# Second-phase reload of the hw2 table into w_all: one DMA split into per-part DMAs, with reordered block prefetch and per-part waits

A Trainium2 kernel in raw Bass, reviewed for correctness before it was run.

## The reference

~~~python
import numpy as np
import jax
import jax.numpy as jnp
def _softmax(x, axis=-1):
    return jax.nn.softmax(x, axis=axis)
def _gelu(x):
    return jax.nn.gelu(x, approximate=True)
def _silu(x):
    return jax.nn.silu(x)
def _sigmoid(x):
    return jax.nn.sigmoid(x)
def _layernorm(x, axis=-1, eps=1e-5):
    m = jnp.mean(x, axis=axis, keepdims=True)
    v = jnp.var(x, axis=axis, keepdims=True)
    return (x - m) / jnp.sqrt(v + eps)
def _scatter_add(tgt, idx, src, axis=0):
    return tgt.at[idx].add(src)
def _segment_sum(src, seg, n):
    return jax.ops.segment_sum(src, seg, n)
kernel_name = 'mk_adj_preln_d1_adj_128_6d1711'
def setup_inputs(seed: int = 0):
    np.random.seed(seed)
    _w = jnp.asarray
    def _rec_inputs():
        import jax
        import jax.numpy as jnp
        _gk = jax.random.key(seed)
        x = -9.806e-05 + 1 * jax.random.normal(jax.random.fold_in(_gk, 1), (8192, 128), jnp.float32)
        _w = (1.0 + jnp.arange(8192, dtype=jnp.float32)) ** -0.5
        _w = _w / _w.mean()
        _pij = jnp.clip(0.000488281 * _w[:, None] * _w[None, :], 0.0, 1.0)
        _a = jax.random.uniform(jax.random.fold_in(_gk, 2), (8192, 8192)) < _pij
        _a = jnp.logical_or(_a, jnp.eye(8192, dtype=bool))
        _af = _a.astype(jnp.float32)
        _af = _af * jax.random.uniform(jax.random.fold_in(_gk, 3), (8192, 8192), jnp.float32, 0.05, 1)
        adj = _af
        return x, adj
    x, adj = _rec_inputs()
    def _L0_gnn_setup():
        import jax, jax.numpy as jnp
        import numpy as np
        def _lap_mul(A, x):
            d = 1.0 / jnp.sqrt(jnp.sum(A, axis=-1))
            return d[:, None] * (A @ (d[:, None] * x))
        key = jax.random.key(seed)
        k1, k2, k3, k4, k5, k6 = jax.random.split(key, 6)
        N, D_IN, D_OUT = (4096, 128, 128)
        x = jax.random.normal(k1, (N, D_IN), dtype=jnp.float32)
        A = jax.random.uniform(k2, (N, N), dtype=jnp.float32)
        s1 = 1.0 / np.sqrt(D_IN)
        W1 = jax.random.uniform(k3, (D_IN, D_OUT), minval=-s1, maxval=s1, dtype=jnp.float32)
        b1 = jax.random.uniform(k4, (D_OUT,), minval=-s1, maxval=s1, dtype=jnp.float32)
        W2 = jax.random.uniform(k5, (D_IN, D_OUT), minval=-s1, maxval=s1, dtype=jnp.float32)
        b2 = jax.random.uniform(k6, (D_OUT,), minval=-s1, maxval=s1, dtype=jnp.float32)
        return {'x': x, 'A': A, 'W1': W1, 'b1': b1, 'W2': W2, 'b2': b2, 'sigma': 1, 'k': 4}
    _L0_gnn_all = _L0_gnn_setup()
    _L0_gnn_in = {k: v for k, v in _L0_gnn_all.items() if k in ('W1', 'b1', 'W2', 'b2', )}
    del _L0_gnn_all
    return {
        "x": x,
        "adj": adj,
        "L0_gnn_W1": _L0_gnn_in["W1"],
        "L0_gnn_b1": _L0_gnn_in["b1"],
        "L0_gnn_W2": _L0_gnn_in["W2"],
        "L0_gnn_b2": _L0_gnn_in["b2"],
    }
def reference(x, adj, L0_gnn_W1, L0_gnn_b1, L0_gnn_W2, L0_gnn_b2):
    import jax
    import jax.numpy as jnp
    def _L0_gnn_ref(x, A, W1, b1, W2, b2, sigma, k):
        import jax, jax.numpy as jnp
        import numpy as np
        def _lap_mul(A, x):
            d = 1.0 / jnp.sqrt(jnp.sum(A, axis=-1))
            return d[:, None] * (A @ (d[:, None] * x))
        z = _lap_mul(A, x) @ W1 + b1
        z = jax.nn.leaky_relu(z, negative_slope=0.1)
        sq = jnp.sum(z * z, axis=-1)
        d2 = sq[:, None] + sq[None, :] - 2.0 * (z @ z.T)
        d2 = jnp.maximum(d2, 0.0)
        S = jnp.sqrt(d2 + 1e-10)
        S = jnp.exp(-S / (2.0 * sigma))
        order = jnp.argsort(-S, axis=-1)
        ranks = jnp.argsort(order, axis=-1)
        S = jnp.where(ranks < k, S, 0.0)
        A2 = S + A
        out = _lap_mul(A2, x) @ W2 + b2
        return out
    h = jnp.maximum(_layernorm(x, axis=-1), 0.0)
    x = x + _L0_gnn_ref(h, adj, L0_gnn_W1, L0_gnn_b1, L0_gnn_W2, L0_gnn_b2, 1, 4)
    return x
_drawn_inputs = setup_inputs
def setup_inputs(seed=0):
    import zlib
    import numpy as np
    out = dict(_drawn_inputs(seed))
    spreads = {}
    factors = {}
    for name, (base, spread) in spreads.items():
        noise = np.random.default_rng([zlib.crc32(name.encode()), seed]).standard_normal(out[name].shape)
        drawn = base * np.exp(spread * noise) if base else spread * noise
        out[name] = jnp.asarray(drawn.astype(out[name].dtype))
    for name, factor in factors.items():
        out[name] = (out[name] * factor).astype(out[name].dtype)
    return out
~~~

## The kernel before

This version passed the check below.

Parts that the change does not touch are left out, as marked.

~~~python
from contextlib import ExitStack
import concourse.bass as bass
import concourse.mybir as mybir
import numpy as np
P = 128
N = 8192
D = 128
TILES = N // P
SLAB = 512
SLABS = N // SLAB
QT = SLAB // P
QUADS = TILES // QT
GROUPS = 8
SPG = SLABS // GROUPS
QPG = QUADS // GROUPS
PREPS = 4
PREP_SLABS = PREPS
PREP_TILES = TILES // PREPS
BATCHES = QUADS // PREPS
PREP_FIRST = 2
PARTS = 4
PART_QUADS = QUADS // PARTS
PART_TILES = TILES // PARTS
RING = 4
BLOCK = QT * SLAB
HALVES = 2
HALF = BLOCK // HALVES
HIGHS = 4
TOPK = 4
PADT = 2
CHUNKS = (((4, False, True), (3, True, False), (4, False, True), (3, True, False), (2, False, False)),
          ((3, True, True), (4, False, True), (3, True, False), (4, False, False), (2, True, False)))
NCHUNKS = len(CHUNKS[0])
CLAMPS = 2
assert all(sum(c[0] for c in cs) == SLABS and sum(c[2] for c in cs) == CLAMPS for cs in CHUNKS)
EARLY = PART_TILES + 4
EARLY_SLABS = (TILES - EARLY) // QT
LAST_QUADS = QUADS - PART_QUADS
EPS_LN = 1e-5
EPS_DIST = 1e-10
SLOPE = 0.1
def build(nc, x, at_blocks, w1, b1, w2, b2, out, w_table, hw2_table, partials):
    f32, f32r, bf16, u32 = mybir.dt.float32, mybir.dt.float32r, mybir.dt.bfloat16, mybir.dt.uint32
    ALU = mybir.AluOpType
    ACT = mybir.ActivationFunctionType
    AX = mybir.AxisListType
    ds = bass.ds
    x_tiles = x.rearrange("(t p) d -> p t d", p=P)
    out_tiles = out.rearrange("(t p) d -> p t d", p=P)
    hw2_tiles = hw2_table.rearrange("(t p) d -> p t d", p=P)
    w_tiles = w_table.rearrange("(t p) d -> p t d", p=P)
    def known(g):
# ... lines 53 to 69 left out
    ADDS = QUADS - 1
    GATHERS = QT * TOPK
    CONSTANTS = 12
    ADD_CREDIT = RING
    MULT_CREDIT = RING
    HALF_CREDIT = HALVES * RING
    TURN = 1
    ctx = ExitStack()
    with ctx:
        def sb(name, shape, dt=f32):
            return ctx.enter_context(nc.sbuf_tensor(name, shape, dt))
        def sem(name):
            return ctx.enter_context(nc.semaphore(name))
# ... lines 83 to 108 left out
        row0 = at(r3, "row0", [P, N])
        w_all = at(r3, "w_all", [P, TILES, D])
        r4 = room(4 * N)
        y_hi = at(r4, "y_hi", [P, TILES, D], f32r)
# ... lines 113 to 119 left out
        part_in = at(r4 + 18432, "part_in", [P, SLAB])
        part_late = at(r4 + 20480, "part_late", [P, (SLABS - EARLY_SLABS) * SLAB])
        rows = [row0, row1]
        r5 = room(4 * RING * BLOCK)
# ... lines 124 to 126 left out
        a_hi = at(ra, "a_hi", [P, HIGHS, HALF], f32r)
        w_first = at(ra, "w_first", [P, PART_TILES, D])
        part_out = at(ra + 8192, "part_out", [P, SLAB])
        nsq = sb("nsq", [P, N], bf16)
# ... lines 131 to 170 left out
        psum = ctx.enter_context(nc.psum_tensor("psum", [P, 8 * SLAB], f32))
# ... lines 172 to 198 left out
        hw2_stored = sem("hw2_stored")
        hw2_loaded = sem("hw2_loaded")
        folded = sem("folded")
        rowsum_ps = sem("rowsum_ps")
# ... lines 203 to 248 left out
        oT_made = sem("oT_made")
        oT_ps = sem("oT_ps")
        xs_loaded = sem("xs_loaded")
        mix_step = sem("mix_step")
        outs_made = sem("outs_made")
        out_stored = sem("out_stored")
        waits_passed = sem("waits_passed")
        def wait_alone(eng, signal, value):
            eng.wait_ge(signal, value)
            eng.sem_inc(waits_passed, 1)
        def split2(k):
            return k, 16 * ((READS1 + k) // RING + 1), k % RING, k
        def early(slab, pos):
            return (slab * PART_QUADS + (READS2 + pos),
                    slab * (16 * PART_QUADS // RING) + 16 * ((READS1 + READS2 + pos) // RING + 1), pos % RING)
        def split3(slab, pos):
            return (slab * LAST_QUADS + (READS2 + READS3 + pos),
                    slab * (16 * LAST_QUADS // RING) + 16 * ((READS1 + READS2 + READS3 + pos) // RING + 1),
                    pos % RING, slab * LAST_QUADS + (READS2 + pos))
        def arrived(eng, this):
            eng.wait_ge(block_loaded[this[2]], this[1])
        def arrived1(eng, slab, pos):
            eng.wait_ge(block_loaded[pos % RING], slab * (16 * QUADS // RING) + 16 * (pos // RING + 1))
        def products_done(eng, count):
            eng.wait_ge(halves, count * HALVES + HALF_CREDIT)
        def each_tile(eng, tile):
            with eng.Fori(0, PART_TILES // 2 + 1) as pair:
                for u in range(2):
                    tile(lambda k, c=0, u=u: pair * (2 * k) + (u * k + c), u)
            for t in range(PART_TILES + 2, EARLY):
                tile(lambda k, c=0, t=t: t * k + c, t % 2, single=t)
            with eng.Fori(0, EARLY_SLABS) as slab:
                for q in range(QT):
                    tile(lambda k, c=0, q=q: slab * (QT * k) + ((EARLY + q) * k + c), q % 2, slab=slab, q=q)
        block = ctx.enter_context(nc.Block())
        @block.sync
        def _(sp):
            sp.dma_start(xn[:, 0:PREP_TILES, :], x_tiles[:, 0:PREP_TILES, :]).then_inc(x_loaded, 16)
            sp.dma_start(w12[:, 0, :], w1).then_inc(small_loaded, 16)
            sp.dma_start(w12[:, 1, :], w2).then_inc(small_loaded, 16)
            sp.dma_start(b1c[:, :], b1.rearrange("(p a) -> p a", a=1)).then_inc(small_loaded, 16)
            sp.wait_ge(row0_clear, 1)
            sp.dma_start(b2row[0:1, :], b2.rearrange("(a d) -> a d", a=1)).then_inc(small_loaded, 16)
            def load(slab, q, slot):
                sp.dma_start(ring[:, slot, :], at_blocks[slab, q, :, :]).then_inc(block_loaded[slot], 16)
            for g in range(GROUPS):
                with sp.Fori(SPG * g, SPG * (g + 1)) as slab:
                    for pos in range(QUADS):
                        if pos < RING:
                            wait_alone(sp, added, slab * ADDS + (ADD_CREDIT + pos - 3))
                        else:
                            wait_alone(sp, added, slab * ADDS + (ADD_CREDIT + max(pos - RING, 1)))
                        if g and pos < RING:
                            later, later_before = (known(h) - mults_through(h, pos + QUADS - RING)
                                                   for h in (g, g - 1))
                            wait_alone(sp, multiplied, (slab - SPG * g) * (known(g) - later + later_before)
                                       + (MULT_CREDIT + mults_before(g) - later_before))
                        elif g and order1(g)[pos - RING][1]:
                            wait_alone(sp, multiplied, (slab - SPG * g) * known(g)
                                       + (MULT_CREDIT + mults_before(g) + mults_through(g, pos - RING)))
                        load(slab, order1(g)[pos][0], pos % RING)
            def slot_free(this):
                wait_alone(sp, halves, this[0] * HALVES + (HALF_CREDIT - HALVES * (RING - 1)))
            sp.wait_ge(added, ADD_CREDIT + SLABS * ADDS)
            for k, (slab, q) in enumerate(blocks2):
                if k < RING:
                    sp.wait_ge(multiplied, MULT_CREDIT + MULTS1 - known(GROUPS - 1)
                               + mults_through(GROUPS - 1, k + QUADS - RING))
                else:
                    sp.wait_ge(halves, (k - RING + 1) * HALVES + HALF_CREDIT)
                load(slab, q, k % RING)
            def reload(slab, pos):
                slot_free(split3(slab, pos))
                load(slab, PART_QUADS + pos, pos % RING)
            def load_early(slab):
                for pos in range(PART_QUADS):
                    slot_free(early(slab, pos))
                    load(slab, pos, pos)
            def store_w(part):
                sp.wait_ge(w_made, part + 1)
                t = slice(part * PART_TILES, (part + 1) * PART_TILES)
                sp.dma_start(w_tiles[:, t, :], w_all[:, t, :] if part else w_first[:, :, :]).then_inc(w_stored, 16)
            def load_x(slab):
                sp.dma_start(xs[:, :].rearrange("p (c d) -> p c d", d=D),
                             x_tiles[:, ds(slab * QT, QT), :]).then_inc(xs_loaded, 16)
            def store_out(slab):
                sp.dma_start(out_tiles[:, ds(slab * QT, QT), :],
                             outs[:, :].rearrange("p (c d) -> p c d", d=D)).then_inc(out_stored, 16)
            def load_part(slab):
                sp.dma_start(part_in[:, :], partials[:, ds(slab * SLAB, SLAB)]).then_inc(part_loaded, 16)
            def store_part(slab):
                wait_alone(sp, part_saved, slab + (1 + TURN))
                sp.dma_start(partials[:, ds(slab * SLAB, SLAB)], part_out[:, :]).then_inc(part_stored, 16)
            load_early(0)
            sp.wait_ge(hw2_stored, 16 * PREPS)
            sp.dma_start(w_first[:, :, :], hw2_tiles[:, 0:PART_TILES, :]).then_inc(hw2_loaded, 16)
            store_w(0)
            with sp.Fori(1, EARLY_SLABS + 1) as slab:
                load_early(slab)
                store_part(slab - 1)
            load_early(EARLY_SLABS + 1)
            sp.wait_ge(row_free, 2 + TILES - 1)
            sp.dma_start(w_all[:, PART_TILES:, :], hw2_tiles[:, PART_TILES:, :]).then_inc(hw2_loaded, 16)
            with sp.Fori(EARLY_SLABS + 2, SLABS - 1) as slab:
                load_early(slab)
            for part in range(1, PARTS):
                store_w(part)
            load_early(SLABS - 1)
            for pos in range(LAST_QUADS):
                reload(0, pos)
                if pos == RING:
                    sp.wait_ge(part_saved, SLABS + TURN)
                    sp.dma_start(partials[:, EARLY_SLABS * SLAB:], part_late[:, :]).then_inc(part_stored, 16)
            sp.wait_ge(part_stored, 16 * (EARLY_SLABS + 1 + TURN))
            load_part(0)
            for pos in range(LAST_QUADS):
                reload(1, pos)
                if pos == PART_QUADS:
                    load_x(0)
                if pos == PART_QUADS + 3:
                    sp.wait_ge(oT_ps, 1)
                    load_part(1)
            with sp.Fori(2, SLABS) as slab:
                for pos in range(LAST_QUADS):
                    reload(slab, pos)
                    if pos == PART_QUADS:
                        wait_alone(sp, outs_made, slab - 1)
                        store_out(slab - 2)
                    if pos == PART_QUADS + 2:
                        wait_alone(sp, out_stored, (slab - 1) * 16)
                        load_x(slab - 1)
                    if pos == PART_QUADS + 3:
                        wait_alone(sp, oT_ps, slab)
                        load_part(slab)
            sp.wait_ge(outs_made, SLABS - 1)
            store_out(SLABS - 2)
            sp.wait_ge(out_stored, 16 * (SLABS - 1))
            load_x(SLABS - 1)
            sp.wait_ge(outs_made, SLABS)
            store_out(SLABS - 1)
            sp.wait_ge(w_stored, 16 * PARTS)
            sp.wait_ge(out_stored, 16 * SLABS)
        @block.gpsimd
        def _(pool):
            nc.gpsimd.memset(b2row[:, :], 0.0).then_inc(row0_clear, 1)
            made = [0]
            def constant(ins):
                made[0] += 1
                ins.then_inc(const_made, 1)
                pool.wait_ge(const_made, made[0])
            constant(nc.gpsimd.memset(ident[:, :], 0.0))
            constant(nc.gpsimd.affine_select(out=ident[:, :], in_=ident[:, :], compare_op=ALU.not_equal, fill=1.0,
                                             base=0, pattern=[[-1, P]], channel_multiplier=1))
            constant(nc.gpsimd.memset(ones[:, :], 1.0))
            constant(nc.gpsimd.memset(neg_ones[:, :], -1.0))
            constant(nc.gpsimd.memset(eps_ln[:, :], EPS_LN))
            constant(nc.gpsimd.memset(eps_dist[:, :], EPS_DIST))
            constant(nc.gpsimd.memset(part_rows[:, :], 0.0))
            for r in (0, 32, 64):
                constant(nc.gpsimd.memset(part_rows[r:r + 1, :], 1.0))
            constant(nc.gpsimd.memset(z_hi[:, N:N + PADT * P].bitcast(f32), 0.0))
            constant(nc.gpsimd.memset(z_lo[:, N:N + PADT * P].bitcast(f32), 0.0))
            assert made[0] == CONSTANTS
            with pool.Fori(0, SLABS) as slab:
                wait_alone(pool, y_made, slab + 1)
                wait_alone(pool, d_row_ps, slab + TURN)
                nc.gpsimd.tensor_tensor(diag[:, :].rearrange("p (c i) -> p c i", c=QT),
                                        ident[:, :].unsqueeze(1).to_broadcast([P, QT, P]),
                                        deg[:, ds(slab * QT, QT)].unsqueeze(2).to_broadcast([P, QT, P]),
                                        ALU.mult).then_inc(diag_made, 1)
            pool.wait_ge(d_row_ps, SLABS + TURN)
            for u in range(2):
                for z2, z in ((z2_hi, z_hi), (z2_lo, z_lo)):
                    zt = z[:, u * P:(u + 1) * P].bitcast(f32)
                    nc.gpsimd.tensor_tensor(z2[:, u, :], zt, zt, ALU.add).then_inc(z2_made, 1)
            pool.wait_ge(sq_lo_made, SLABS)
            for u in range(2):
                nc.gpsimd.memset(top_v[u][:, :], 0.0).then_inc(tops_clear, 1)
                nc.gpsimd.memset(top_i[u][:, :], 0).then_inc(tops_clear, 1)
            pool.wait_ge(tops_clear, 4)
            def tile(at_tile, u, slab=None, q=None, single=None):
                wait_alone(pool, row_free, at_tile(1, 1))
                for kept, found in ((v_all, top_v), (i_all, top_i)):
                    nc.gpsimd.tensor_copy(kept[:, ds(at_tile(1), 1), :].rearrange("p a k -> p (a k)"),
                                          found[u][:, 0:TOPK]).then_inc(top_saved, 1)
                start = 0
                for i, (size, _, mine) in enumerate(CHUNKS[u]):
                    if mine:
                        wait_alone(pool, score_saved, at_tile(NCHUNKS, i + 1 + 2))
                        part = rows[u][:, start * SLAB:(start + size) * SLAB]
                        nc.gpsimd.tensor_scalar(part, part, 0.0, None, ALU.min).then_inc(clamped, 1)
                    start += size
                wait_alone(pool, score_ps, at_tile(NCHUNKS, NCHUNKS))
                for z2, z in ((z2_hi, z_hi), (z2_lo, z_lo)):
                    zt = z[:, ds(at_tile(P, 2 * P), P)].bitcast(f32)
                    nc.gpsimd.tensor_tensor(z2[:, u, :], zt, zt, ALU.add).then_inc(z2_made, 1)
            each_tile(pool, tile)
            for u in range(2):
                pool.wait_ge(row_free, TILES + 1 + u)
                nc.gpsimd.tensor_copy(v_all[:, TILES + u, :], top_v[u][:, 0:TOPK]).then_inc(top_saved, 1)
                nc.gpsimd.tensor_copy(i_all[:, TILES + u, :], top_i[u][:, 0:TOPK]).then_inc(top_saved, 1)
            pool.wait_ge(top_saved, 2 * (PADT + TILES))
            pool.wait_ge(w_stored, 16 * PARTS)
            def gathers(slab, first):
                if not first:
# ... lines 454 to 467 left out
        def _(act):
# ... lines 469 to 489 left out
            def prepare(part):
# ... lines 491 to 505 left out
                wait_alone(act, hw_saved, (part + 1) * (2 * BATCHES))
                act.dma_start(hw2_tiles[:, ds(part * PREP_TILES, PREP_TILES), :],
                              hw2_out[:, :, :]).then_inc(hw2_stored, 16)
            def sweep1(g, slab, first=False):
# ... lines 510 to 584 left out
            def tile(at_tile, u, slab=None, q=None, single=None):
                def negate(i):
# ... lines 587 to 589 left out
                    nc.scalar.activation(part, part, ACT.Copy, scale=-1.0).then_inc(negated, 1)
                if single == PART_TILES + 2:
                    act.wait_ge(top_saved, 2 * (PADT + PART_TILES))
                    similarities(slice(0, PART_TILES))
                if single == PART_TILES + 3:
                    roots(slice(0, PART_TILES))
                act.wait_ge(row_free, at_tile(1, 1))
                start = 0
# ... lines 598 to 611 left out
            act.wait_ge(top_saved, 2 * (PADT + TILES))
            similarities(slice(PART_TILES, TILES))
            roots(slice(PART_TILES, TILES))
            for part in range(1, PARTS):
                t = slice(part * PART_TILES, (part + 1) * PART_TILES)
                act.wait_ge(w_made, part + 1)
                nc.scalar.activation(w_hi[:, t, :], w_all[:, t, :], ACT.Copy).then_inc(w_hi_made, 1)
            for i in range(SLABS - EARLY_SLABS):
                products_done(act, READS2 + (EARLY_SLABS + i + 1) * PART_QUADS)
                nc.scalar.activation(part_late[:, i * SLAB:(i + 1) * SLAB], bank(7 - i), ACT.Copy).then_inc(part_saved, 1)
            act.wait_ge(part_stored, 16 * (EARLY_SLABS + TURN))
            act.wait_ge(w_stored, 16)
            for pos in range(LAST_QUADS):
# ... lines 625 to 641 left out
        def _(dve):
# ... lines 643 to 672 left out
            LT = PREP_TILES
# ... lines 674 to 712 left out
                if g == 0:
                    sweep1(0, True)
                with dve.Fori(max(SPG * g, 1), SPG * (g + 1)) as slab:
                    sweep1(slab)
            def low_parts(this):
                for hf in range(HALVES):
                    here = slice(hf * HALF, (hf + 1) * HALF)
                    dve.wait_ge(hi_made, this[3] * HALVES + (hf + 1))
                    nc.vector.tensor_tensor(ring_lo[:, this[2], here], ring[:, this[2], here],
                                            a_hi[:, (HALVES * this[2] + hf) % HIGHS, :].bitcast(f32),
                                            ALU.subtract).then_inc(lo_made, 1)
            def split_squares(slab):
                if slab:
                    dve.wait_ge(sq_lo_made, slab)
                dve.wait_ge(sq_hi_made, slab + 1)
                nc.vector.tensor_tensor(rest[:, :], bank(5), nsq[:, ds(slab * SLAB, SLAB)],
                                        ALU.subtract).then_inc(sq_rest, 1)
                dve.wait_ge(sq_mid_made, slab + 1)
                dve.wait_ge(sq_rest, slab + (1 + TURN))
                nc.vector.tensor_tensor(nsq[64:96, ds(slab * SLAB, SLAB)], rest[64:96, :], sq_mid[64:96, :],
                                        ALU.subtract).then_inc(sq_lo_made, 1)
            def z_of(slab):
                up = bank(slab % 4)
                dve.wait_ge(d_row_made, slab + (1 + TURN))
                products_done(dve, start2[slab + 1])
                if slab:
                    dve.wait_ge(zsq_made, slab)
                if slab >= SPG:
                    nc.vector.tensor_tensor(u_sum[:, :], up, xu[:, ds(slab * SLAB, SLAB)],
                                            ALU.add).then_inc(u_step, 1)
                    dve.wait_ge(u_step, slab - (SPG - 1))
                    nc.vector.tensor_tensor(u_sum[:, :], u_sum[:, :], d_row[:, :], ALU.mult).then_inc(z_scaled, 1)
                else:
                    nc.vector.tensor_tensor(u_sum[:, :], up, d_row[:, :], ALU.mult).then_inc(z_scaled, 1)
                dve.wait_ge(z_scaled, slab + 1)
                nc.vector.tensor_scalar(u_sum[:, :], u_sum[:, :], b1c[:, 0:1], None, ALU.add).then_inc(z_shifted, 1)
                dve.wait_ge(z_shifted, slab + 1)
                nc.vector.scalar_tensor_tensor(z_slab[:, :], u_sum[:, :], SLOPE, u_sum[:, :], ALU.mult,
                                               ALU.max).then_inc(z_slab_made, 1)
            def z_low(slab):
                dve.wait_ge(z_hi_made, slab + 1)
                nc.vector.tensor_tensor(z_lo[:, ds(slab * SLAB, SLAB)], z_slab[:, :],
                                        z_hi[:, ds(slab * SLAB, SLAB)].bitcast(f32),
                                        ALU.subtract).then_inc(z_made, 1)
            dve.wait_ge(partial_saved, SLABS - SPG)
            dve.wait_ge(hw2_stored, 16 * PREPS)
            for k in range(READS2 + 4):
                if k < QUADS:
                    dve.wait_ge(y_hi_made, k + 1)
                    t = slice(k * QT, (k + 1) * QT)
                    nc.vector.tensor_tensor(y_lo[:, t, :], hw1[:, t, :], y_hi[:, t, :].bitcast(f32),
                                            ALU.subtract).then_inc(y_lo_made, 1)
                if k < READS2:
                    low_parts(split2(k))
                if k == 2:
                    degrees(SLABS - 1)
                    nc.vector.tensor_copy(rowsum[:, :], row_ps).then_inc(rowsum_saved, 1)
                if k - 3 in start2[1:]:
                    split_squares(start2.index(k - 3) - 1)
                if k in start2[1:]:
                    z_of(start2.index(k) - 1)
                if k - 1 in start2[1:]:
                    z_low(start2.index(k - 1) - 1)
            dve.wait_ge(sq_lo_made, SLABS)
            dve.wait_ge(tops_clear, 4)
            dve.sem_inc(row_free, 2)
            def degrees2(t):
                dve.wait_ge(root2_made, 1 + (t.start > 0))
                inverse_root(deg2[:, t], rowsum[:, t], root[:, t], newton[:, t])
            def sums2(t):
                dve.wait_ge(kern_made, 1 + (t.start > 0))
                step(nc.vector.tensor_reduce(near_sum[:, t], kern[:, t, :], AX.X, ALU.add))
                nc.vector.tensor_tensor(rowsum[:, t], rowsum[:, t], near_sum[:, t], ALU.add).then_inc(sum2_made, 1)
                dve.wait_ge(sum2_made, 1 + (t.start > 0))
            def tile(at_tile, u, slab=None, q=None, single=None):
                if single == PART_TILES + 2:
                    dve.wait_ge(rowsum_saved, 1)
                    sums2(slice(0, PART_TILES))
                if single == PART_TILES + 3:
                    degrees2(slice(0, PART_TILES))
                    dve.wait_ge(hw2_loaded, 16)
                    scale_w(0)
                dve.wait_ge(negated, at_tile(NCHUNKS - CLAMPS, NCHUNKS - CLAMPS))
                wait_alone(dve, clamped, at_tile(CLAMPS, CLAMPS))
                nc.vector.max(top_v[u][:, :], rows[u][:, :]).then_inc(max_found, 1)
                wait_alone(dve, max_found, at_tile(1, 1))
                nc.vector.max_index(top_i[u][:, :], top_v[u][:, :], rows[u][:, :]).then_inc(row_free, 1)
            def scale_w(part):
                t = slice(part * PART_TILES, (part + 1) * PART_TILES)
                w = w_all[:, t, :] if part else w_first[:, :, :]
                nc.vector.tensor_tensor(w, w, deg2[:, t].unsqueeze(2).to_broadcast([P, PART_TILES, D]),
                                        ALU.mult).then_inc(w_made, 1)
            def low_w(part):
                t = slice(part * PART_TILES, (part + 1) * PART_TILES)
                dve.wait_ge(w_hi_made, part)
                nc.vector.tensor_tensor(w_lo[:, t, :], w_all[:, t, :], w_hi[:, t, :].bitcast(f32),
                                        ALU.subtract).then_inc(w_lo_made, 1)
            each_tile(dve, tile)
            sums2(slice(PART_TILES, TILES))
            degrees2(slice(PART_TILES, TILES))
            dve.wait_ge(hw2_loaded, 32)
            for part in range(1, PARTS):
                scale_w(part)
                if part > 1:
                    low_w(part - 1)
            low_w(PARTS - 1)
            def neighbour(slab, c):
                if c == 0:
                    dve.wait_ge(gathered, slab * (16 * GATHERS) + 16 * GATHERS)
                rows_c = gat[:, c * TOPK * D:(c + 1) * TOPK * D]
                g3 = rows_c.rearrange("p (k d) -> p k d", d=D)
                weights = kern[:, ds(slab * QT + c, 1), :].rearrange("p t k -> p (t k)")
                nc.vector.tensor_tensor(g3, g3, weights.unsqueeze(2).to_broadcast([P, TOPK, D]),
                                        ALU.mult).then_inc(near_step, 1)
                wait_alone(dve, near_step, slab * QT + (c + 1))
                nc.vector.tensor_reduce(near[:, c * D:(c + 1) * D], rows_c.rearrange("p (k d) -> p d k", d=D),
                                        AX.X, ALU.add).then_inc(near_made, 1)
            def output(slab, stage):
                m3 = mix[:, :].rearrange("p (c d) -> p c d", d=D)
                if stage == 0:
                    dve.wait_ge(near_made, slab * QT + QT)
                    dve.wait_ge(oT_ps, slab + 1)
                    nc.vector.tensor_tensor(mix[:, :], bank(4), near[:, :], ALU.add).then_inc(mix_step, 1)
                elif stage == 1:
                    wait_alone(dve, mix_step, slab * 3 + 1)
                    nc.vector.tensor_tensor(m3, m3, deg2[:, ds(slab * QT, QT)].unsqueeze(2).to_broadcast([P, QT, D]),
                                            ALU.mult).then_inc(mix_step, 1)
                elif stage == 2:
                    dve.wait_ge(mix_step, slab * 3 + 2)
                    nc.vector.tensor_tensor(m3, m3, b2all[:, :].unsqueeze(1).to_broadcast([P, QT, D]),
                                            ALU.add).then_inc(mix_step, 1)
                else:
                    dve.wait_ge(mix_step, slab * 3 + 3)
                    dve.wait_ge(xs_loaded, slab * 16 + 16)
                    nc.vector.tensor_tensor(outs[:, :], mix[:, :], xs[:, :], ALU.add).then_inc(outs_made, 1)
            for pos in range(LAST_QUADS):
                low_parts(split3(0, pos))
            def last_pass(slab):
                for pos in range(LAST_QUADS):
                    low_parts(split3(slab, pos))
                    if 2 <= pos < 2 + QT:
                        neighbour(slab - 1, pos - 2)
                    if QUADS // 2 <= pos < QUADS // 2 + 4:
                        output(slab - 1, pos - QUADS // 2)
            last_pass(1)
            with dve.Fori(1, SLABS // 2) as pair:
                for odd in range(2):
                    last_pass(pair * 2 + odd)
            for c in range(QT):
                neighbour(SLABS - 1, c)
            for stage in range(4):
                output(SLABS - 1, stage)
        @block.tensor
        def _(pe):
            for signal in (rowsum_ps, d_row_ps):
                pe.sem_inc(signal, TURN)
            pe.wait_ge(const_made, CONSTANTS)
            pe.wait_ge(small_loaded, 64)
            nc.tensor.matmul(bank(4)[:, 0:D], ones[:, :], b2row[:, :], start=True, stop=True).then_inc(b2_ps, 1)
            pe.wait_ge(b2_made, 1)
            pe.sem_inc(multiplied, MULT_CREDIT)
            pe.sem_inc(halves, HALF_CREDIT)
            def prepare(b):
                pe.wait_ge(h_made, b + 1)
                for c in range(QT):
                    ins = nc.tensor.transpose(bank(4)[:, c * P:(c + 1) * P], hs[:, c, :], ident[:, :])
                ins.then_inc(hT_ps, 1)
                pe.wait_ge(hT_made, b + 1)
                for c in range(QT):
                    ins = nc.tensor.matmul(bank(5, 2)[:, c * 2 * D:(c + 1) * 2 * D], hT[:, c * P:(c + 1) * P],
                                           w12[:, :, :].rearrange("p w d -> p (w d)"), start=True, stop=True)
                ins.then_inc(hw_ps, 1)
            def product(dst, q, slot, first, last):
                for c in range(QT):
                    ins = nc.tensor.matmul(dst, hw1[:, q * QT + c, :], ring[:, slot, c * SLAB:(c + 1) * SLAB],
                                           start=first and c == 0, stop=last and c == QT - 1)
                ins.then_inc(multiplied, 1)
            for g in range(GROUPS):
                if g > 2:
                    pe.wait_ge(partial_saved, SPG * (g - 2))
                with pe.Fori(SPG * g, SPG * (g + 1)) as slab:
                    batches = range(BATCHES if g * SPG < PREP_SLABS else 0)
                    first_batches = batches[:PREP_FIRST] if g else batches
                    for j in first_batches:
                        prepare(slab * BATCHES + j)
                    dst = psum[:, ds((slab - SPG * g + SPG * (g % 2)) * SLAB, SLAB)]
                    for pos, (q, mult) in enumerate(order1(g)):
                        if mult:
                            pe.wait_ge(y_made, q + 1)
                            arrived1(pe, slab, pos)
                            product(dst, q, pos % RING, q == 0, q == known(g) - 1)
                    for j in batches[len(first_batches):]:
                        prepare(slab * BATCHES + j)
                    pe.wait_ge(folded, slab * 2 + (2 + TURN))
                    for c in range(QT):
                        ins = nc.tensor.matmul(row_ps[:, ds(slab * QT + c, 1)], colsum[:, c * P:(c + 1) * P],
                                               ones[:, 0:1], start=True, stop=True)
                    ins.then_inc(rowsum_ps, 1)
            def split_product(dst, v_hi, v_lo, q, this, first, last):
                for hf in range(HALVES):
                    turn = this[3] * HALVES + (hf + 1)
                    pe.wait_ge(hi_made, turn)
                    for c in range(QT // HALVES):
# ... lines 916 to 957 left out
            def tile(at_tile, u, slab=None, q=None, single=None):
                pe.wait_ge(z2_made, at_tile(2, 2))
                start = 0
                for i, (size, upper, _) in enumerate(CHUNKS[u]):
# ... lines 962 to 969 left out
                    pe.wait_ge(score_saved, at_tile(NCHUNKS, i + 1))
                    cols = [slice((start + c) * SLAB, (start + c + 1) * SLAB) for c in range(size)]
                    for c, j in enumerate(cols):
                        nc.tensor.matmul(bank(4 * upper + c), z2_hi[:, u, :], z_hi[:, j], start=True, stop=False)
# ... lines 974 to 983 left out
            each_tile(pe, tile)
            pe.wait_ge(part_saved, EARLY_SLABS + TURN)
            for q in range(PART_QUADS):
                early_product(bank(7), EARLY_SLABS, q)
            pe.wait_ge(score_saved, 2 + TILES * NCHUNKS)
            with pe.Fori(EARLY_SLABS + 1, SLABS) as slab:
                for q in range(PART_QUADS):
                    early_product(psum[:, ds(slab * -SLAB + (EARLY_SLABS + 7) * SLAB, SLAB)], slab, q)
            def transposes(slab, first=False):
                pe.wait_ge(oT_made, slab + 1)
# ... lines 994 to 996 left out
                for c in range(QT):
                    here = slice(c * P, (c + 1) * P)
                    nc.tensor.matmul(bank(4)[:, here], oT[:, here], ident[:, :], start=True, stop=False)
                    ins = nc.tensor.matmul(bank(4)[:, here], part_in[:, here], ident[:, :], start=False, stop=True)
                ins.then_inc(oT_ps, 1)
            def last_pass(slab, odd, first=False):
                for pos in range(LAST_QUADS):
                    split_product(bank(odd), w_hi, w_lo, PART_QUADS + pos, split3(slab, pos), pos == 0,
                                  pos == LAST_QUADS - 1)
                    if pos == PART_QUADS - 1:
                        transposes(slab - 1, first)
            pe.wait_ge(w_lo_made, PARTS - 1)
            for pos in range(LAST_QUADS):
                split_product(bank(0), w_hi, w_lo, PART_QUADS + pos, split3(0, pos), pos == 0, pos == LAST_QUADS - 1)
# ... lines 1011 to 1015 left out
def kernel(x, adj, L0_gnn_W1, L0_gnn_b1, L0_gnn_W2, L0_gnn_b2):
# ... lines 1017 to 1027 left out
    aps = {k: nc.dram_tensor(k, list(a.shape), f32, kind="ExternalInput").ap() for k, a in arrays.items()}
    out = nc.dram_tensor("out", [N, D], f32, kind="ExternalOutput").ap()
    w_table = nc.dram_tensor("w_table", [N, D], f32, kind="Internal").ap()
    partials = nc.dram_tensor("partials", [P, N], f32, kind="Internal").ap()
    hw2_table = nc.dram_tensor("hw2_table", [N, D], f32, kind="Internal").ap()
# ... lines 1033 to 1036 left out
~~~

## The change

The reload of parts 1 to 3 of the hw2 table into `w_all` becomes three 1 MiB DMAs instead of one 3 MiB DMA. VectorE waits for each part separately, so scaling part 1 no longer has to wait for all of `w_all`. The prefetch of slab `EARLY_SLABS + 1` moves between the second and third of these loads. The first two parts therefore lead the queue, and TensorE's next blocks still go ahead of the last part.

~~~diff
--- before.py
+++ after.py
@@ -345,11 +345,14 @@
             store_w(0)
             with sp.Fori(1, EARLY_SLABS + 1) as slab:
                 load_early(slab)
                 store_part(slab - 1)
-            load_early(EARLY_SLABS + 1)
             sp.wait_ge(row_free, 2 + TILES - 1)
-            sp.dma_start(w_all[:, PART_TILES:, :], hw2_tiles[:, PART_TILES:, :]).then_inc(hw2_loaded, 16)
+            for part in range(1, PARTS):
+                t = slice(part * PART_TILES, (part + 1) * PART_TILES)
+                if part == PARTS - 1:
+                    load_early(EARLY_SLABS + 1)
+                sp.dma_start(w_all[:, t, :], hw2_tiles[:, t, :]).then_inc(hw2_loaded, 16)
             with sp.Fori(EARLY_SLABS + 2, SLABS - 1) as slab:
                 load_early(slab)
             for part in range(1, PARTS):
                 store_w(part)
@@ -809,10 +812,10 @@
                                         ALU.subtract).then_inc(w_lo_made, 1)
             each_tile(dve, tile)
             sums2(slice(PART_TILES, TILES))
             degrees2(slice(PART_TILES, TILES))
-            dve.wait_ge(hw2_loaded, 32)
             for part in range(1, PARTS):
+                dve.wait_ge(hw2_loaded, 16 * (part + 1))
                 scale_w(part)
                 if part > 1:
                     low_w(part - 1)
             low_w(PARTS - 1)
~~~

## The check

The check is the build for the chip, then a run in the instruction-level simulator with its race detector on. The run must end, and the outputs must be finite and agree with the reference within bounds. The ways it can end:

A. it passes
B. a data race: two accesses to the same memory (SBUF, PSUM or DRAM) that nothing orders, a PSUM bank conflict among them
C. a semaphore race: a wait that different increments can meet, or an increment or clear that is not ordered with a wait and can change what the wait sees
D. deadlock or hang: instructions wait on each other for ever, whether the build finds the cycle, the simulator stops, or the run times out
E. NaN or inf turns up in an output or on the way
F. wrong values: finite, but they differ from the reference by more than the check allows
G. a read of memory that was never written or still holds another tile's data, or an access out of bounds
H. the build refuses the kernel: no space, an operand or instruction that the hardware rules do not allow, or a check of the builder such as low-precision accumulation
I. the chip stops the program with an error

## The review, before the run

Constants: PART_TILES = 16, EARLY = 20, EARLY_SLABS = 11, PARTS = 4, RING = PART_QUADS = 4.

**Semaphore `hw2_loaded` (least trusted).**
- Increments are 16 for `w_first`, then 16 each for parts 1, 2 and 3, 64 in all.
- VectorE waits for 16 inside tile 19, then for `16 * (part + 1)` = 32, 48, 64. The totals match and no wait is unreachable.
- The 16 wait is clean. The new loads follow `sp.wait_ge(row_free, 2 + TILES - 1)`, which VectorE reaches only after tile 19.
- The 32 and 48 waits are doubtful. Parts 1 and 2 are issued back to back on SP with no completion wait between them. Part 3 may also be in flight when VectorE asks for 32.
- The Trainium skill's page on DMA bandwidth and descriptors warns of this: each DMA posts up to 16 separate increments, so a later DMA's early ones can fill an earlier DMA's count. On silicon, one semaphore per part would be the sound form.
- The version that passed already contains this shape. `store_w(0)` to `store_w(3)` all increment `w_stored` from SP with no visible wait on it between them.
- ScalarE's `act.wait_ge(w_stored, 16)` guards `a_hi`, which overlays `w_first`. ScalarE reaches it only after slab 15's products, and `load_early(SLABS - 1)` follows all four stores in SP order. So stores 1 to 3 are already issued when the 16 wait runs.
- A detector that treats same-queue DMA increments as unordered should have refused that. One difference remains: store 0 is far earlier in time than store 1, while parts 1 and 2 overlap in flight. A detector that looks at DMAs in flight together could still object.
- VectorE also arrives late. After `row_free` reaches 65 it still runs max and max_index over 8192 columns, then the sums and roots. Parts 1 and 2 should have landed by then.

**`w_all` over `row0`.**
- `row_free` starts with 2 credits, so 65 means tiles 0 to 62 are finished. Tile 62 is the last even tile and so the last user of `row0`; tile 63 uses `row1`.
- ScalarE's negation and Pool's clamp of `row0` precede that tile's `max` through `negated` and `clamped`. Safe.

**Ordering lost by the move.**
- Before, the `w_all` load followed `load_early(12)`, so it also implied that slab 11's products were done.
- Those products run from the ring into bank 7 and do not use `row0`.
- VectorE and ScalarE reach the `w_hi` and `w_lo` writes only after their own tile loops, and therefore after the score matmuls they depend on. `low_w` still waits `w_hi_made`. No visible access needs the old ordering.

**Deadlock.**
- SP now waits for `row_free` 65 before loading slab 12. The tile loops need only slabs 0 to 10, and slab 11 was loaded in `Fori(1, EARLY_SLABS + 1)`. Nothing before tile 62 needs slab 12.
- `load_early(12)` waits for slab 11's products. These need slab 11's blocks and `part_saved` ≥ 12, which ScalarE gives for slab 10. Neither depends on part 3.
- Part 3 is issued before the remaining slabs and before `store_w(1)`, so `w_made` can reach 4. ScalarE's `w_hi` and its later part saves then proceed.

**Ring and `block_loaded`.** Slabs are still loaded in the order 0 to 15. `early(slab, pos)` values and the per-slot counts are unchanged, and slab 12 is loaded exactly once.

**Shapes and coverage.** Slices 16:32, 32:48 and 48:64 cover the old `PART_TILES:` range exactly, on both `w_all` and `hw2_tiles`. `hw2_tiles` was complete at `hw2_stored` ≥ 16 * PREPS. No unwritten read.

**Later users.** `store_w(part)` waits for `w_made`, and `scale_w(part)` touches only its own slice.

**Numerics.** The arithmetic and its order are unchanged.

The forecast rests on the `w_stored` precedent for the shared semaphore; every other suspicion is closed by code.

Chances: A 56%, B 5%, C 33%, D 2%, E 0.5%, F 1.5%, G 1%, H 0.5%, I 0.5%.

Forecast: A.

## The result

The version failed with a semaphore race.

~~~text
SemaphoreRace: DVE (I-7661) waits for semaphore $128 hw2_loaded >= 32, which can be met by SP (I-2005) (incremented it to 32) and also by SP (I-2019) (incremented it to 64): on hardware the wait may pass after either.
~~~

## The repair

A later version passed the same check. Against the failing version:

~~~diff
--- before.py
+++ after.py
@@ -807,20 +807,20 @@
                                         ALU.mult).then_inc(w_made, 1)
             def low_w(part):
                 t = slice(part * PART_TILES, (part + 1) * PART_TILES)
                 dve.wait_ge(w_hi_made, part)
                 nc.vector.tensor_tensor(w_lo[:, t, :], w_all[:, t, :], w_hi[:, t, :].bitcast(f32),
                                         ALU.subtract).then_inc(w_lo_made, 1)
             each_tile(dve, tile)
             sums2(slice(PART_TILES, TILES))
             degrees2(slice(PART_TILES, TILES))
+            dve.wait_ge(hw2_loaded, 16 * PARTS)
             for part in range(1, PARTS):
-                dve.wait_ge(hw2_loaded, 16 * (part + 1))
                 scale_w(part)
                 if part > 1:
                     low_w(part - 1)
             low_w(PARTS - 1)
             def neighbour(slab, c):
                 if c == 0:
                     dve.wait_ge(gathered, slab * (16 * GATHERS) + 16 * GATHERS)
                 rows_c = gat[:, c * TOPK * D:(c + 1) * TOPK * D]
                 g3 = rows_c.rearrange("p (k d) -> p k d", d=D)
~~~

## Why

The fault lies in two places taken together. On SP the new loop issues three loads that raise one semaphore:

`sp.dma_start(w_all[:, t, :], hw2_tiles[:, t, :]).then_inc(hw2_loaded, 16)`

On VectorE, `dve.wait_ge(hw2_loaded, 16 * (part + 1))` tries to tell those loads apart by the count.

The arithmetic is as follows. The load into `w_first` brings `hw2_loaded` to 16. SP then waits for `row_free` 65, which VectorE reaches only after tile 62. VectorE's wait for 16 stands in tile 19, so it is past before any of the three new loads exists.

After that, part 1 adds 16 (to 32), part 2 adds 16 (to 48) and part 3 adds 16 (to 64). SP waits for no completion between parts 1 and 2. Between parts 2 and 3 stands only `load_early(EARLY_SLABS + 1)`, whose waits are on `halves`. Nothing makes part 3 wait for part 1 to land, or for VectorE to pass its wait for 32.

The message names exactly this: the wait for 32 can be met by I-2005 "(incremented it to 32)" and also by I-2019 "(incremented it to 64)". The totals identify them as parts 1 and 3. The instruction numbers agree if each call takes one number: part 2 would be 2006, and the four blocks of `load_early`, each a wait, a `sem_inc` and a DMA, would be 2007 to 2018. A value of 32 can therefore be made up partly of a later load's increments, and it does not prove that part 1 is in `w_all`. The wait for 48 has the same weakness by the same reasoning. The message names only the wait for 32.

The repair removes the per-part wait and puts `dve.wait_ge(hw2_loaded, 16 * PARTS)` before the loop. The semaphore receives 64 in all, so 64 is reached only when every load has delivered its full count, in whatever order the increments arrive. This is a cure and does not merely quiet the checker, because no set of increments short of all of them meets the wait.

The SP side is unchanged in the repaired version. Splitting the load and moving the prefetch were therefore not faults in themselves.

The repair gives up what the split waits were for. Scaling part 1 now waits for part 3, which SP issues behind `load_early(EARLY_SLABS + 1)`. A separate semaphore for each part would keep the early start (not run).

Two things remain open. The message does not say why it names part 3 and not part 2. Nor does the evidence show why `act.wait_ge(w_stored, 16)`, a partial wait on a semaphore raised by four stores, passes the same check. Some of the lines that might order it are left out.

## On a chip

Yes, it could do harm. The Trainium skill's page on DMA bandwidth and descriptors states that one DMA's completion arrives as separate increments from up to 16 engines, and that a later DMA's early increments can fill an earlier one's count, with stale data seen on trn2. By the code, `scale_w(1)` could then multiply bytes of `w_all` that have not landed, and unscaled rows landing later would overwrite the result; no chip run of this kernel is shown.

## The review in hindsight

The review named the cause. It put `hw2_loaded` first as least trusted, worked out the waits for 32 and 48, cited the rule and said that one semaphore per part would be the sound form. It then gave C 33% and chose A.

The step that went wrong is: "A detector that treats same-queue DMA increments as unordered should have refused that." It let the passing `w_stored` wait decide the forecast, as a sign that the checker accepts this shape. The review itself noted that the two cases differ in time and that a detector could still object. That they are otherwise ordered alike was not shown, and lines that could differ are left out. An unexplained pass elsewhere cannot close a suspicion; a wait on SP for the earlier load to land, before the next is issued, could have, and the diff has none.

"Parts 1 and 2 should have landed by then" is an argument from timing, and timing orders nothing.

Other semaphores in view pointed the other way. `small_loaded`, raised by several DMAs, is waited for at its full total (64). The ring gives each slot its own `block_loaded`.

## What to carry to other kernels

When one DMA is split into several on the same semaphore, check every wait that asks for less than the total issued so far or possibly in flight. Unless each load is known to have landed before the next is issued, a partial count does not say which load it came from. Wait for the full total of all loads on it that may be in flight, as the repair does, or give each load in flight its own semaphore, as the skill page advises. Neither issue order on one queue nor a consumer that arrives late replaces that ordering.
